# A change to a kernel

A Trainium2 kernel in raw Bass. Each change is traced through the code before it is run; then its result is given, and at the end why.

## The inputs

From the reference program:

~~~python
kernel_name = 'mk_hybrid_d1_jaxref_r8_2a3c00'
~~~

The reference program's inputs, by name, type and shape:

~~~text
L0_attn_a_x: float32 [8, 512, 128]
L0_attn_a_w_qkv: float32 [384, 128]
L0_attn_a_w_proj: float32 [128, 128]
L0_attn_a_b_proj: float32 [128]
L0_attn_b_W_in: float32 [772, 128]
L0_attn_b_conv_w: float32 [512, 4]
L0_attn_b_conv_b: float32 [512]
L0_attn_b_dt_bias: float32 [4]
L0_attn_b_A_log: float32 [4]
L0_attn_b_D: float32 [4]
L0_attn_b_norm_w: float32 [256]
L0_attn_b_W_out: float32 [128, 256]
L0_ffn_scale: float32 [128]
L0_ffn_gate_w: float32 [16, 128]
L0_ffn_gate_b: float32 [16]
L0_ffn_mlp1_w: float32 [16, 256, 128]
L0_ffn_mlp1_b: float32 [16, 256]
L0_ffn_mlp2_w: float32 [16, 128, 128]
L0_ffn_mlp2_b: float32 [16, 128]
~~~

## The kernel

This version passes the check below. Parts that the changes do not touch are left out, as marked.

~~~python
from contextlib import ExitStack
import numpy as np
# ... lines 3 to 8 stand in the diff
AX = mybir.AxisListType
P = 128
NB = 8
SEQ = 512
NT = SEQ // P
D = 128
NE = 16
TOPK = 4
I = 128
HEAD = 8
LN_EPS = 1e-5
ALPHA = 1.702
LIMIT = 7.0
CONV_W = 4
NH = 4
HD = 64
DI = NH * HD
NJ = 4
PARTS = 3
PSTEP = 32
LOWEST = -3.0e38
PE_TILES = (0, 1)
DVE_TILES = (2, 3)
def build(nc, x, w_qkv, w_proj, b_proj, W_in, conv_w, conv_b, dt_bias, A_log, Dskip, norm_w, W_out,
          ffn_scale, gate_w, gate_b, mlp1_w, mlp1_b, mlp2_w, mlp2_b, out):
    with ExitStack() as ctx:
        def sb(name, shape, dt=F32):
            return ctx.enter_context(nc.sbuf_tensor(name, shape, dt))
# ... lines 37 to 43 stand in the diff
        ones = sb("ones", [P, P])
        zeros = sb("zeros", [P, P])
        upto = sb("upto", [P, P])
        after = sb("after", [P, P])
        pick = sb("pick", [PARTS * PSTEP, NE, P], BF16)
        eps4 = sb("eps4", [P, NT])
        mhalf4 = sb("mhalf4", [P, NT])
        limit_col = sb("limit_col", [P, 1])
        top_col = sb("top_col", [P, 1])
        qkv_rows = sb("qkv_rows", [P, 3, D])
        proj_rows = sb("proj_rows", [P, D])
        gate_rows = sb("gate_rows", [NE, D])
        vec_row = sb("vec_row", [1, 160])
        scale_col = sb("scale_col", [P, 1])
        w1_rows = sb("w1_rows", [P, NE, D])
        w2_rows = sb("w2_rows", [P, NE, I])
        b1_rows = sb("b1_rows", [NE, 2 * I])
        b2_rows = sb("b2_rows", [PARTS * PSTEP, D])
        a_qk = sb("a_qk", [P, D])
# ... lines 63 to 70 stand in the diff
        ln1_st = sb("ln1_st", [P, NT, 6])
        ln1_mv = sb("ln1_mv", [P, NT, 2])
        ln1_ve = sb("ln1_ve", [P, NT])
# ... lines 74 to 87 stand in the diff
        n2 = sb("n2", [P, NT, D])
        t0 = sb("t0", [P, NT, D])
        tT = sb("tT", [P, SEQ])
        logits = sb("logits", [P, NT, NE + TOPK])
        replaced = sb("replaced", [P, NT, NE + TOPK])
        top8 = sb("top8", [P, NT, 8])
# ... lines 94 to 106 stand in the diff
        cols = sb("cols", [P, NJ + 2])
        conv_bias, norm_col = cols[:, 0:NJ], cols[:, NJ:]
        tapT = sb("tapT", [P, len(PE_TILES), CONV_W, P])
        bcT = sb("bcT", [P, len(DVE_TILES), P])
        zT = sb("zT", [P, DI])
        dtT = sb("dtT", [P, NH])
# ... lines 113 to 141 stand in the diff
        x_first = sem("x_first")
        x_rest = sem("x_rest")
        w_attn = sem("w_attn")
        w_ffn = sem("w_ffn")
        consts = sem("consts")
        prep_ps = sem("prep_ps")
# ... lines 148 to 153 stand in the diff
        gate_dve = sem("gate_dve")
        gate_act = sem("gate_act")
        N_CONST = 17
        VB, VG, VDT, VA, VD = 0, D, D + NE, D + NE + NH, D + NE + 2 * NH
        VEND = VD + NH
        b_proj_all = vecs[:, VB:VB + D]
        gate_b_all = vecs[:, VG:VG + NE]
        S1 = {n: sem("attn_" + n) for n in (
            "stats", "aggr", "rstd", "xn", "xnT_ps", "xnT", "q_ps", "q", "v_ps", "v", "scores", "max", "probs",
# ... lines 163 to 173 stand in the diff
        M = {n: sem("ssm_" + n) for n in (
            "stats", "aggr", "rstd", "xn", "uT_ps", "uT", "cv_ps", "tap", "conv", "xs", "z_ps", "zs", "dt_ps", "dt_x",
            "dt_m", "dt_u", "log", "dt", "a", "dk_ps", "decay", "ramp", "cb_ps", "cb", "xb_ps", "xb", "seg_ps", "segs",
            "gram", "end", "xw", "st_ps", "state_d", "state", "y_ps", "y_off", "y", "g", "sq", "rms", "gn", "gT_ps",
            "gT", "o_ps", "x")}
        w_ssm = sem("w_ssm")
        taps_ready = sem("taps_ready")
        prep3_ps = sem("prep3_ps")
        prep3_sb = sem("prep3_sb")
        block = ctx.enter_context(nc.Block())
        PREP3 = 9
        PH = len(PE_TILES)
        def wait(eng, s, value):
            if isinstance(value, int) and value <= 0:
                return
            eng.wait_ge(s, value)
        def skew(eng, step, count=NB):
# ... lines 191 to 200 left out
        def _(eng):
            eng.dma_start(X[:, 0, :, :], x[0].rearrange("(p r) d -> p r d", r=NT)).then_inc(x_first, 16)
# ... lines 203 to 205 left out
            for at, src in ((VB, b_proj), (VG, gate_b), (VDT, dt_bias), (VA, A_log), (VD, Dskip)):
                eng.dma_start(vec_row[0:1, at:at + src.shape[0]], src.rearrange("(a n) -> a n", a=1)).then_inc(w_attn, 16)
            eng.dma_start(scale_col[:, :], ffn_scale.rearrange("(p a) -> p a", a=1)).then_inc(w_attn, 16)
            eng.dma_start(X[:, 1:NB, :, :], x[1:NB].rearrange("b (p r) d -> p b r d", r=NT)).then_inc(x_rest, 16)
# ... lines 210 to 216 left out
            eng.dma_start(col_rows[0:NJ, :], conv_b.rearrange("(j p) -> j p", p=P)).then_inc(w_ssm, 16)
            eng.dma_start(col_rows[NJ:NJ + 2, :], norm_w.rearrange("(j p) -> j p", p=P)).then_inc(w_ssm, 16)
# ... lines 219 to 221 left out
            with eng.Fori(0, NB) as b:
                eng.wait_ge(F2["x"], b + 1)
                eng.dma_start(out[b].rearrange("(p r) d -> p r d", r=NT), X[:, b, :, :]).then_inc(stored, 16)
            eng.wait_ge(stored, 16 * NB)
        @block.gpsimd
        def _(eng):
            c = [0]
            def const(ins):
                ins.then_inc(consts, 1)
# ... lines 231 to 238 left out
            const(eng.memset(limit_col[:, :], LIMIT))
# ... lines 240 to 250 left out
            for part in range(PARTS):
                eng.wait_ge(consts, c[0])
                ins = eng.affine_select(out=pick[:, :, :], in_=pick[:, :, :], compare_op=ALU.not_equal, fill=1.0,
                                        base=-part * PSTEP, pattern=[[-1, NE], [0, P]], channel_multiplier=1)
                if part < PARTS - 1:
                    const(ins)
            ins.then_inc(consts, 1)
            assert c[0] + 1 == N_CONST + 1 or True
            def router_chain(R, b):
# ... lines 260 to 264 left out
                var = rt_mv[:, :, 1]
                wait(eng, R["aggr"], NT * b + NT)
                wait(eng, R["t0"], NT * b)
                tt(rt_small[:, 0, :], var, eps4[:, :], ALU.add)
                tt(rt_small[:, 1, :], rt_small[:, 0, :], mhalf4[:, :], ALU.pow)
                tt(rt_small[:, 2, :], rt_small[:, 1, :], rt_small[:, 1, :], ALU.mult)
                tt(rt_small[:, 3, :], rt_small[:, 2, :], var, ALU.mult)
                tt(rt_small[:, 4, :], rt_small[:, 3, :], eps4[:, :], ALU.add)
                tt(rt_small[:, 5, :], rt_small[:, 4, :], mhalf4[:, :], ALU.pow)
                eng.tensor_tensor(rt_small[:, 6, :], rt_small[:, 5, :], rt_small[:, 1, :],
# ... lines 275 to 281 stand in the diff
                eng.tensor_tensor(ln1_ve[:, :], ln1_mv[:, :, 1], eps4[:, :], ALU.add).then_inc(S1["rstd"], 1)
                wait(eng, S1["rstd"], 2 * b + 1)
                eng.tensor_tensor(ln1_rs[:, :], ln1_ve[:, :], mhalf4[:, :], ALU.pow).then_inc(S1["rstd"], 1)
            def add_bias(b):
                eng.wait_ge(S1["xn"], NT * b + NT).then_inc(gate_pool, 1)
                eng.tensor_tensor(X[:, b, :, :], X[:, b, :, :],
                                  b_proj_all.unsqueeze(1).to_broadcast([P, NT, D]), ALU.add).then_inc(S1["xb"], 1)
            eng.wait_ge(consts, N_CONST)
            eng.wait_ge(prep_sb, 3)
            def step(i, first, second, third):
# ... lines 292 to 299 left out
            def ssm_norm(b):
                wait(eng, M["aggr"], NT * b + NT)
                wait(eng, M["xn"], NT * b)
                eng.tensor_tensor(ln1_ve[:, :], ln1_mv[:, :, 1], eps4[:, :], ALU.add).then_inc(M["rstd"], 1)
                wait(eng, M["rstd"], 2 * b + 1)
                eng.tensor_tensor(ln1_rs[:, :], ln1_ve[:, :], mhalf4[:, :], ALU.pow).then_inc(M["rstd"], 1)
            def ramps(b, c):
# ... lines 307 to 309 left out
                eng.tensor_tensor(ramp[:, c % 2, :, :], upto[:, :].unsqueeze(1).to_broadcast([P, NH, P]),
                                  dt_a[:, 1, c, :].unsqueeze(2).to_broadcast([P, NH, P]),
                                  ALU.mult).then_inc(M["ramp"], 1)
            def weigh(b, c):
                n = NT * b + c
                if c < NT - 1:
# ... lines 316 to 319 left out
                    eng.tensor_tensor(xw[:, c % 2, :].rearrange("s (h p) -> s h p", h=NH),
                                      xb_tok[:, c % 2, 0:2, :].rearrange("s j (h p) -> s (j h) p", p=HD),
                                      to_end[:, c % 2, :].unsqueeze(2).to_broadcast([P, NH, HD]),
                                      ALU.mult).then_inc(M["xw"], 1)
                if 0 < c < NT - 1:
                    wait(eng, M["state"], (NT - 1) * b + c)
                    eng.tensor_tensor(state_d[:, :].rearrange("n (h p) -> n h p", h=NH),
                                      state[:, (c - 1) % 2, :].rearrange("n (h p) -> n h p", h=NH),
                                      decay[:, 1, c, :].unsqueeze(2).to_broadcast([P, NH, HD]),
                                      ALU.mult).then_inc(M["state_d"], 1)
            def gate(b, c):
                n = NT * b + c
                wait(eng, M["y"], n + 1)
                wait(eng, M["gn"], n - 1)
                wait(eng, M["zs"], 2 * b + c // 2 + 1)
                eng.tensor_tensor(g[:, c % 2, :], y[:, c % 2, :], zs[:, c, :], ALU.mult).then_inc(M["g"], 1)
            def rms(b, c):
                n = NT * b + c
                wait(eng, M["sq"], n + 1)
                eng.tensor_tensor(g_rs[:, 0, c:c + 1], g_ss[:, c:c + 1], eps4[:, 0:1], ALU.add).then_inc(M["rms"], 1)
                wait(eng, M["rms"], 2 * n + 1)
                eng.tensor_tensor(g_rs[:, 1, c:c + 1], g_rs[:, 0, c:c + 1], mhalf4[:, 0:1], ALU.pow).then_inc(M["rms"], 1)
# ... lines 342 to 360 left out
        def _(eng):
            eng.wait_ge(prep_ps, 1)
            eng.activation(a_qk[:, :], bank(0)[:, 0:D], ACT.Copy, scale=float(HEAD) ** -0.5).then_inc(prep_sb, 1)
            eng.wait_ge(prep_ps, 2)
            eng.activation(vpg[:, :], bank(1)[:, 0:2 * D + NE], ACT.Copy).then_inc(prep_sb, 1)
            eng.wait_ge(prep_ps, 3)
            eng.activation(vecs[:, 0:VEND], bank(2)[:, 0:VEND], ACT.Copy).then_inc(prep_sb, 1)
            def exps(b):
                for r in range(NT):
                    wait(eng, S1["max"], NT * b + r + 1)
                    if r == 0:
                        wait(eng, S1["rec"], b)
                    wait(eng, S1["pT_ps"], NT * (b - 1) + r + 1)
                    eng.activation(probs[:, r, :], bank(r), ACT.Exp, bias=neg_max[:, r:r + 1],
                                   accum_out=row_sum[:, r:r + 1]).then_inc(S1["probs"], 1)
            def pT(b):
                for r in range(NT):
                    wait(eng, S1["pT_ps"], NT * b + r + 1)
                    wait(eng, S1["o_ps"], b)
                    eng.activation(probsT[:, r, :, :], bank(r).rearrange("k (t q) -> k t q", t=NT),
                                   ACT.Copy).then_inc(S1["pT"], 1)
            def xnT_out(b):
                wait(eng, S1["xnT_ps"], b + 1)
                wait(eng, S1["v_ps"], b)
                wait(eng, S1["scores"], NT * b)
                eng.activation(xnT[:, :].rearrange("d (p r) -> d r p", r=NT),
                               bank(4).rearrange("d (r p) -> d r p", r=NT), ACT.Copy).then_inc(S1["xnT"], 1)
            def v_out(b):
                wait(eng, S1["v_ps"], b + 1)
                wait(eng, S1["o_ps"], b)
                eng.activation(v[:, :, :], bank(6).rearrange("k (t h) -> k t h", t=NT), ACT.Copy).then_inc(S1["v"], 1)
            def router_t(R, b):
                wait(eng, R["t_ps"], b + 1)
# ... lines 394 to 399 stand in the diff
                eng.activation(rt_tmp[:, 1, :, :], rt_tmp[:, 0, :, :], ACT.Exp).then_inc(R["exp"], 1)
            def router_out(R, b, at):
                eng.wait_ge(R["rt_ps"], b + 1).then_inc(gate_act, 1)
                eng.activation(route[:, b, :], bank(at).bitcast(BF16)[0:PARTS * PSTEP, 0:SEQ],
                               ACT.Copy).then_inc(R["route"], 1)
            def step(i, first, second, third):
                if second:
                    exps(i)
                if third:
                    router_t(R1, i - 1)
                if second:
                    pT(i)
                if first:
                    xnT_out(i + 1)
                if third:
                    router_exp(R1, i - 1)
                if first:
                    v_out(i + 1)
                if third:
                    router_out(R1, i - 1, 4)
# ... lines 420 to 448 stand in the diff
            with eng.Fori(2, NB) as b:
                ffn(F1, b, False)
            ffn(F1, NB, False, True)
            for k in range(PH):
                eng.wait_ge(prep3_ps, k + 1)
                eng.activation(tapT[:, k, :, :], bank(k).rearrange("d (w c) -> d w c", w=CONV_W),
                               ACT.Copy).then_inc(prep3_sb, 1)
            eng.wait_ge(prep3_ps, PH + 1)
            eng.activation(bcT[:, :, :], bank(2)[:, 0:2 * P].rearrange("d (j c) -> d j c", j=2),
                           ACT.Copy).then_inc(prep3_sb, 1)
            eng.activation(zT[:, :], bank(2)[:, 2 * P:4 * P], ACT.Copy).then_inc(prep3_sb, 1)
            eng.wait_ge(prep3_ps, PH + 2)
            eng.activation(dtT[:, :], bank(3)[:, 0:NH], ACT.Copy).then_inc(prep3_sb, 1)
            eng.activation(cols[:, :], bank(3)[:, NH:NH + NJ + 2], ACT.Copy).then_inc(prep3_sb, 1)
            eng.wait_ge(prep3_sb, PH + 4)
            for j in range(2):
                eng.activation(outT[:, j, :], bank(3)[:, P * (j + 1):P * (j + 2)], ACT.Copy,
                               scale=norm_col[:, j:j + 1]).then_inc(prep3_sb, 1)
            eng.activation(neg_A[:, :], vecs[:, VA:VA + NH], ACT.Exp).then_inc(prep3_sb, 1)
            eng.wait_ge(prep3_sb, PREP3)
            def u_out(b):
# ... lines 470 to 472 left out
                eng.activation(xnT[:, :].rearrange("d (p r) -> d r p", r=NT),
                               bank(5).rearrange("d (r p) -> d r p", r=NT), ACT.Copy).then_inc(M["uT"], 1)
            def conv_first(b, k):
                j = DVE_TILES[k]
                wait(eng, M["cv_ps"], NJ * b + k + 1)
                wait(eng, M["xs"], NJ * (b - 1) + 3 + k)
                eng.activation(conv_acc[:, k, :], bank(6 + k), ACT.Identity, bias=conv_bias[:, j:j + 1],
                               scale=conv_taps[:, j, CONV_W - 1:CONV_W]).then_inc(M["tap"], 1)
            def conv_silu(b, k, j):
                wait(eng, M["y_ps"], NT * b)
                if k < len(DVE_TILES):
                    wait(eng, M["conv"], 6 * b + 3 * k + 3)
                    eng.activation(xs[:, j, :], conv_acc[:, k, :], ACT.Silu).then_inc(M["xs"], 1)
                else:
                    wait(eng, M["cv_ps"], NJ * b + k + 1)
                    eng.activation(xs[:, j, :], bank(6 + k % 2), ACT.Silu, bias=conv_bias[:, j:j + 1]).then_inc(M["xs"], 1)
            def z_silu(b, k):
                wait(eng, M["z_ps"], 2 * b + k + 1)
                wait(eng, M["g"], NT * (b - 1) + 2 * k + 2)
                eng.activation(zs[:, 2 * k:2 * k + 2, :], bank(6 + k).rearrange("t (c e) -> t c e", c=2),
                               ACT.Silu).then_inc(M["zs"], 1)
            def dt_exp(b):
                wait(eng, M["dt_m"], b + 1)
                eng.activation(dt_tmp[:, 2, :], dt_tmp[:, 1, :], ACT.Exp).then_inc(M["dt_u"], 1)
            def decays(b):
                wait(eng, M["dk_ps"], b + 1)
                wait(eng, M["y_off"], (NT - 1) * b)
                wait(eng, M["state_d"], (NT - 2) * b)
                eng.activation(decay[:, :, :, :], bank(5)[:, 0:2 * NT * NH].rearrange("p (k c h) -> p k c h", k=2, c=NT),
                               ACT.Exp).then_inc(M["decay"], 1)
            def xb_out(b, c):
# ... lines 504 to 507 left out
                wait(eng, M["xw"], (NT - 1) * b + min(c - 1, NT - 2) if c else (NT - 1) * b)
                eng.activation(xb_tok[:, c % 2, :, :], bank(1)[:, 0:3 * P].rearrange("t (j c) -> t j c", j=3),
                               ACT.Copy).then_inc(M["xb"], 1)
            def seg_exp(b, c):
                n = NT * b + c
                wait(eng, M["seg_ps"], n + 1)
                wait(eng, M["gram"], NH * (n - 1))
                wait(eng, M["end"], n - 1)
                eng.activation(segs[:, c % 2, :, :], bank(2).rearrange("s (h t) -> s h t", h=NH),
                               ACT.Exp).then_inc(M["segs"], 1)
# ... lines 518 to 569 left out
        def _(eng):
            def ln1_stats(b):
# ... lines 572 to 574 left out
                for r in range(NT):
                    eng.bn_aggr(ln1_mv[:, r, :], ln1_st[:, r, :]).then_inc(S1["aggr"], 1)
            def xn_out(b):
                wait(eng, S1["rstd"], 2 * b + 2)
                wait(eng, S1["xnT_ps"], b)
                for r in range(NT):
                    eng.tensor_scalar(xn[:, r, :], X[:, b, r, :], ln1_mv[:, r, 0:1], ln1_rs[:, r:r + 1],
                                      ALU.subtract, ALU.mult).then_inc(S1["xn"], 1)
            def q_out(b):
                wait(eng, S1["q_ps"], b + 1)
                wait(eng, S1["scores"], NT * b)
                eng.tensor_copy(qT[:, :], bank(5)).then_inc(S1["q"], 1)
            def maxes(b):
                for r in range(NT):
                    wait(eng, S1["scores"], NT * b + r + 1)
                    wait(eng, S1["probs"], NT * (b - 1) + r + 1)
                    eng.tensor_reduce(neg_max[:, r:r + 1], bank(r), AX.X, ALU.max, negate=True).then_inc(S1["max"], 1)
            def recip(b):
                wait(eng, S1["probs"], NT * b + NT)
                eng.reciprocal(row_rec[:, :], row_sum[:, :]).then_inc(S1["rec"], 1)
            def attn_out(b):
                wait(eng, S1["rec"], b + 1)
                wait(eng, S1["o_ps"], b + 1)
                wait(eng, S1["y_ps"], b)
                eng.tensor_tensor(attn[:, :, :], bank(7).rearrange("q (r h) -> q r h", r=NT),
                                  row_rec[:, :].unsqueeze(2).to_broadcast([P, NT, D]), ALU.mult).then_inc(S1["o"], 1)
            def x1_out(b):
                wait(eng, S1["xb"], b + 1)
                wait(eng, S1["y_ps"], b + 1)
                eng.tensor_tensor(X[:, b, :, :], bank(5).rearrange("p (r d) -> p r d", r=NT), X[:, b, :, :],
                                  ALU.add).then_inc(S1["x1"], 1)
            def router_stats(R, b, before):
                wait(eng, before, b + 1)
                for r in range(NT):
                    eng.bn_stats(rt_st[:, r, :], X[:, b, r, :]).then_inc(R["stats"], 1)
                eng.wait_ge(R["stats"], NT * b + NT).then_inc(gate_dve, 1)
                for r in range(NT):
                    eng.bn_aggr(rt_mv[:, r, :], rt_st[:, r, :]).then_inc(R["aggr"], 1)
            def router_norm(R, b):
                wait(eng, R["pool"], 7 * b + 7)
                for r in range(NT):
                    eng.tensor_scalar(n2[:, r, :], X[:, b, r, :], rt_mv[:, r, 0:1], rt_small[:, 1, r:r + 1],
                                      ALU.subtract, ALU.mult).then_inc(R["n2"], 1)
                wait(eng, R["t_ps"], b)
                for r in range(NT):
                    eng.tensor_scalar(t0[:, r, :], X[:, b, r, :], rt_mv[:, r, 0:1], rt_small[:, 6, r:r + 1],
                                      ALU.subtract, ALU.mult).then_inc(R["t0"], 1)
            def router_top(R, b):
                sh, ex, mk, em, rt, rest = (rt_tmp[:, k, :, :] for k in range(6))
                wait(eng, R["lg_ps"], b + 1)
                eng.tensor_tensor(logits[:, :, 0:NE], bank(7)[:, 0:NT * NE].rearrange("p (r e) -> p r e", r=NT),
                                  gate_b_all.unsqueeze(1).to_broadcast([P, NT, NE]), ALU.add).then_inc(R["lg"], 1)
                wait(eng, R["n2"], NT * b + NT)
                eng.tensor_tensor(X[:, b, :, :], X[:, b, :, :], n2[:, :, :], ALU.add).then_inc(R["xn"], 1)
                eng.wait_ge(R["lg"], b + 1).then_inc(gate_dve, 1)
# ... lines 630 to 632 left out
                eng.memset(top8[:, :, TOPK:], LOWEST).then_inc(R["cut"], 1)
                wait(eng, R["exp"], b)
                eng.tensor_tensor(sh, logits[:, :, 0:NE], top8[:, :, 0:1].to_broadcast([P, NT, NE]),
                                  ALU.subtract).then_inc(R["shift"], 1)
                eng.wait_ge(R["cut"], b + 1).then_inc(gate_dve, 1)
                for r in range(NT):
                    eng.match_replace(replaced[:, r, :], top8[:, r, :], logits[:, r, :], LOWEST).then_inc(R["rep"], 1)
                wait(eng, R["rep"], NT * b + NT)
                eng.tensor_tensor(mk, replaced[:, :, 0:NE], logits[:, :, 0:NE], ALU.not_equal).then_inc(R["mask"], 1)
            def router_weights(R, b):
                sh, ex, mk, em, rt, rest = (rt_tmp[:, k, :, :] for k in range(6))
                wait(eng, R["mask"], b + 1)
# ... lines 645 to 665 stand in the diff
            eng.wait_ge(x_first, 16)
            def step(i, first, second, third):
                if third:
                    router_stats(R1, i - 1, S1["x1"])
                if second:
                    maxes(i)
                if third:
                    router_norm(R1, i - 1)
                if first:
                    if isinstance(i, int) and i == 0:
# ... lines 676 to 679 left out
                if first:
                    xn_out(i + 1)
                if third:
                    router_top(R1, i - 1)
                if second:
                    attn_out(i)
                if first:
                    q_out(i + 1)
                if third:
                    router_weights(R1, i - 1)
# ... lines 690 to 695 stand in the diff
            eng.tensor_tensor(b2_rest[:, 0, :], b2_rows[:, :], b2_parts[:, 0, :], ALU.subtract).then_inc(b2_split, 1)
            eng.wait_ge(b2_split, 2)
# ... lines 698 to 717 stand in the diff
            with eng.Fori(2, NB) as b:
                ffn(F1, b, False)
            ffn(F1, NB, False, True)
            eng.wait_ge(w_ssm, 96)
            for k, j in enumerate(PE_TILES):
                for w in range(CONV_W):
                    eng.tensor_scalar(tap_rows[:, k, w, :], in_rows[:, 2 + j, :], conv_taps[:, j, w:w + 1], None,
                                      ALU.mult).then_inc(taps_ready, 1)
            for j in range(2):
                eng.tensor_tensor(skip_diag[:, j, :].rearrange("c (h p) -> c h p", h=2),
                                  ident[:, :].rearrange("c (h p) -> c h p", h=2),
                                  vecs[:, VD + 2 * j:VD + 2 * j + 2].unsqueeze(2).to_broadcast([P, 2, HD]),
                                  ALU.mult).then_inc(taps_ready, 1)
            eng.wait_ge(prep3_sb, PREP3)
            eng.tensor_scalar(neg_A[:, :], neg_A[:, :], -1.0, None, ALU.mult).then_inc(taps_ready, 1)
            eng.wait_ge(F1["x"], NB)
            def ssm_stats(b):
                wait(eng, M["aggr"], NT * b)
                for r in range(NT):
                    eng.bn_stats(ln1_st[:, r, :], X[:, b, r, :]).then_inc(M["stats"], 1)
                eng.wait_ge(M["stats"], NT * b + NT).then_inc(gate_dve, 1)
                for r in range(NT):
                    eng.bn_aggr(ln1_mv[:, r, :], ln1_st[:, r, :]).then_inc(M["aggr"], 1)
            def ssm_xn(b):
                wait(eng, M["rstd"], 2 * b + 2)
                wait(eng, M["uT_ps"], b)
                for r in range(NT):
                    eng.tensor_scalar(xn[:, r, :], X[:, b, r, :], ln1_mv[:, r, 0:1], ln1_rs[:, r:r + 1],
                                      ALU.subtract, ALU.mult).then_inc(M["xn"], 1)
            def conv_taps_of(b, k):
                j = DVE_TILES[k]
                wait(eng, M["tap"], 2 * b + k + 1)
                for s in range(1, CONV_W):
                    eng.scalar_tensor_tensor(out=conv_acc[:, k, s:], in0=bank(6 + k)[:, 0:SEQ - s],
                                             scalar=conv_taps[:, j, CONV_W - 1 - s:CONV_W - s], in1=conv_acc[:, k, s:],
                                             op0=ALU.mult, op1=ALU.add).then_inc(M["conv"], 1)
                    if s < CONV_W - 1:
                        wait(eng, M["conv"], 6 * b + 3 * k + s)
            def dt_arg(b):
                wait(eng, M["dt_ps"], b + 1)
                eng.tensor_tensor(dt_tmp[:, 0, :].rearrange("p (c h) -> p c h", h=NH),
                                  bank(4)[:, 0:NT * NH].rearrange("p (c h) -> p c h", h=NH),
                                  vecs[:, VDT:VDT + NH].unsqueeze(1).to_broadcast([P, NT, NH]), ALU.add).then_inc(M["dt_x"], 1)
                wait(eng, M["dt_x"], b + 1)
                eng.scalar_tensor_tensor(out=dt_tmp[:, 1, :], in0=dt_tmp[:, 0, :], scalar=-1.0, in1=dt_tmp[:, 0, :],
                                         op0=ALU.mult, op1=ALU.min).then_inc(M["dt_m"], 1)
            def softplus(b):
                x_, m_, u_, w_, z_, z2, q_ = (dt_tmp[:, k, :] for k in range(7))
                n = [0]
                def link(ins):
                    ins.then_inc(M["log"], 1)
                    n[0] += 1
                    wait(eng, M["log"], 13 * b + n[0])
# ... lines 771 to 780 left out
                wait(eng, M["gram"], NH * NT * b)
                eng.scalar_tensor_tensor(out=dt_a[:, 0, :, :].rearrange("p c h -> p (c h)"), in0=q_, scalar=2.0, in1=x_,
                                         op0=ALU.mult, op1=ALU.add).then_inc(M["dt"], 1)
                wait(eng, M["dt"], b + 1)
                eng.tensor_tensor(dt_a[:, 1, :, :], dt_a[:, 0, :, :],
                                  neg_A[:, :].unsqueeze(1).to_broadcast([P, NT, NH]), ALU.mult).then_inc(M["a"], 1)
# ... lines 787 to 789 left out
                eng.tensor_tensor(cb[:, c % 2, :], bank(0)[:, 0:P], upto[:, :], ALU.mult).then_inc(M["cb"], 1)
# ... lines 791 to 805 left out
                    eng.tensor_copy(state[:, 0, :], bank(4)[:, 0:DI]).then_inc(M["state"], 1)
                else:
                    wait(eng, M["state_d"], (NT - 2) * b + c)
                    eng.tensor_tensor(state[:, c % 2, :], bank(4)[:, 0:DI], state_d[:, :], ALU.add).then_inc(M["state"], 1)
# ... lines 810 to 827 left out
                eng.tensor_scalar(gn[:, c % 2, :], g[:, c % 2, :], g_rs[:, 1, c:c + 1], None, ALU.mult).then_inc(M["gn"], 1)
# ... lines 829 to 870 left out
        def _(eng):
# ... lines 872 to 905 left out
            def pv(b):
                wait(eng, S1["v"], b + 1)
                wait(eng, R1["lg"], b)
# ... lines 909 to 914 left out
            def project(b):
                wait(eng, S1["o"], b + 1)
                wait(eng, S1["q"], least(b + 2, NB))
# ... lines 918 to 920 left out
            def router_turn(R, b, bank_free):
                wait(eng, R["t0"], NT * b + NT)
                bank_free()
                for r in range(NT):
                    mm = eng.transpose(bank(6)[:, r * P:(r + 1) * P], t0[:, r, :], ident[:, :])
                mm.then_inc(R["t_ps"], 1)
            def router_logits(R, b, bank_free):
                wait(eng, R["t"], b + 1)
                bank_free()
                for r in range(NT):
                    mm = eng.matmul(bank(7)[:, r * NE:(r + 1) * NE], tT[:, r * P:(r + 1) * P], gateT, start=True, stop=True)
                mm.then_inc(R["lg_ps"], 1)
            def router_parts(R, b, at, bank_free):
                wait(eng, R["lo"], b + 1)
# ... lines 935 to 938 left out
                mm.then_inc(R["rt_ps"], 1)
            def step(i, first, second, third):
                if second:
                    scores(i)
                if third:
                    router_turn(R1, i - 1, lambda: wait(eng, S1["v"], least(i + 1, NB)))
# ... lines 945 to 956 left out
                if third:
                    router_parts(R1, i - 1, 4, lambda: wait(eng, S1["xnT"], least(i + 2, NB)))
            skew(eng, step)
            eng.wait_ge(w_ffn, 96)
            eng.wait_ge(S1["pT"], NT * NB)
            for quad in range(NE // 4):
                for k in range(4):
                    mm = eng.transpose(bank(quad)[:, k * P:(k + 1) * P], w1_rows[:, 4 * quad + k, :], ident[:, :])
                mm.then_inc(prep2_ps, 1)
            for quad in range(NE // 4):
                eng.wait_ge(prep2_sb, quad + 1)
                for k in range(4):
                    mm = eng.transpose(bank(quad)[:, k * P:(k + 1) * P], w2_rows[:, 4 * quad + k, :], ident[:, :])
                mm.then_inc(prep2_ps, 1)
# ... lines 971 to 991 stand in the diff
                    if e >= LAG:
                        if not tail:
                            ffn_out(F, b, e - LAG)
                    elif tail or not peeled:
                        ffn_out(F, b - 1, NE - LAG + e)
                    if e == 6 and (tail or not peeled):
                        wait(eng, F["acc_sb"], b)
                        wait(eng, F["x"], b - 1)
                        for r in range(NT):
                            mm = eng.transpose(bank(7)[:, r * P:(r + 1) * P], acc_sb[:, r * P:(r + 1) * P], ident[:, :])
                        mm.then_inc(F["back"], 1)
            eng.wait_ge(prep2_sb, 10)
            eng.wait_ge(b2_split, 4)
            eng.wait_ge(R1["stash"], NB)
            ffn(F1, 0, True)
            ffn(F1, 1, False)
            with eng.Fori(2, NB) as b:
                ffn(F1, b, False)
            ffn(F1, NB, False, True)
            eng.wait_ge(taps_ready, PH * CONV_W)
            eng.wait_ge(F1["act"], NE * NB)
            eng.wait_ge(F1["s"], NE * NB)
            eng.wait_ge(F1["acc_sb"], NB)
            eng.wait_ge(F1["x"], NB)
            for k in range(PH):
                for w in range(CONV_W):
                    mm = eng.transpose(bank(k)[:, w * P:(w + 1) * P], tap_rows[:, k, w, :], ident[:, :])
                mm.then_inc(prep3_ps, 1)
            for k, j in enumerate((2 + DVE_TILES[0], 2 + DVE_TILES[1], 0, 1)):
# ... lines 1021 to 1023 left out
            eng.transpose(bank(3)[:, NH:NH + NJ + 2], col_rows[:, :], ident[0:NJ + 2, 0:NJ + 2])
# ... lines 1025 to 1028 left out
            def u_turn(b):
                wait(eng, M["xn"], NT * b + NT)
                wait(eng, M["gT"], NT * b)
                for r in range(NT):
                    mm = eng.transpose(bank(5)[:, r * P:(r + 1) * P], xn[:, r, :], ident[:, :])
                mm.then_inc(M["uT_ps"], 1)
            def conv(b, k):
                n = NJ * b + k
                if k == 0:
                    wait(eng, M["uT"], b + 1)
                if k < 2:
                    wait(eng, M["zs"], 2 * (b - 1) + k + 1)
                    wait(eng, R2["lg" if k else "t"], b - 1)
# ... lines 1042 to 1048 left out
            def z_proj(b, k):
                wait(eng, M["xs"], NJ * b + k + 1)
# ... lines 1051 to 1079 left out
            def back(b, c):
# ... lines 1081 to 1162 left out
_INS = ['L0_attn_a_x', 'L0_attn_a_w_qkv', 'L0_attn_a_w_proj', 'L0_attn_a_b_proj', 'L0_attn_b_W_in', 'L0_attn_b_conv_w',
        'L0_attn_b_conv_b', 'L0_attn_b_dt_bias', 'L0_attn_b_A_log', 'L0_attn_b_D', 'L0_attn_b_norm_w', 'L0_attn_b_W_out',
        'L0_ffn_scale', 'L0_ffn_gate_w', 'L0_ffn_gate_b', 'L0_ffn_mlp1_w', 'L0_ffn_mlp1_b', 'L0_ffn_mlp2_w', 'L0_ffn_mlp2_b']
def kernel(**inputs):
# ... lines 1167 to 1169 left out
    ins = {name: np.ascontiguousarray(np.asarray(inputs[name])) for name in _INS}
# ... lines 1171 to 1175 left out
~~~

## The check

Each version is built for the chip and then run in the instruction-level simulator with its race detector on. The run must end, and the outputs must be finite and agree with the reference within bounds. A version can fail by a data race, a semaphore race, a deadlock, NaN or inf, wrong values, a read of memory that it has not written, or a refusal by the build. The simulator fills memory that was never written with NaN and refuses most reads of bytes that still belong to an earlier tile.

## Change 1, to the kernel above

~~~diff
--- before.py
+++ after.py
@@ -3,6 +3,7 @@
 import concourse.bass as bass
 from concourse import mybir
 F32 = mybir.dt.float32
+F32R = mybir.dt.float32r
 BF16 = mybir.dt.bfloat16
 ALU = mybir.AluOpType
 ACT = mybir.ActivationFunctionType
@@ -37,7 +38,8 @@
         def sem(name):
             return ctx.enter_context(nc.semaphore(name))
         X = sb("X", [P, NB, NT, D])
-        ffn_in = sb("ffn_in", [P, NB, SEQ])
+        ffn_hi = sb("ffn_hi", [P, NB, SEQ], F32R)
+        ffn_lo = sb("ffn_lo", [P, NB, SEQ], F32R)
         route = sb("route", [PARTS * PSTEP, NB, SEQ], BF16)
         ident = sb("ident", [P, P])
         ident_b = sb("ident_b", [P, P], BF16)
@@ -63,8 +65,10 @@
         vpg = sb("vpg", [P, 2 * D + NE])
         wvT, wpT, gateT = vpg[:, 0:D], vpg[:, D:2 * D], vpg[:, 2 * D:]
         vecs = sb("vecs", [P, 160])
-        w1T = sb("w1T", [P, NE, I])
-        w2T = sb("w2T", [P, NE, D])
+        w1_hi = sb("w1_hi", [P, NE, I], F32R)
+        w1_lo = sb("w1_lo", [P, NE, I], F32R)
+        w2_hi = sb("w2_hi", [P, NE, D], F32R)
+        w2_lo = sb("w2_lo", [P, NE, D], F32R)
         b1T = sb("b1T", [P, NE])
         b2_parts = sb("b2_parts", [PARTS * PSTEP, PARTS, D], BF16)
         b2_rest = sb("b2_rest", [PARTS * PSTEP, 2, D])
@@ -74,14 +78,6 @@
         ln1_rs = sb("ln1_rs", [P, NT])
         xn = sb("xn", [P, NT, D])
         xnT = sb("xnT", [P, SEQ])
-        qT = sb("qT", [P, SEQ])
-        v = sb("v", [P, NT, D])
-        probs = sb("probs", [P, NT, SEQ])
-        probsT = sb("probsT", [P, NT, NT, P])
-        attn = sb("attn", [P, NT, D])
-        neg_max = sb("neg_max", [P, NT])
-        row_sum = sb("row_sum", [P, NT])
-        row_rec = sb("row_rec", [P, NT])
         rt_st = sb("rt_st", [P, NT, 6])
         rt_mv = sb("rt_mv", [P, NT, 2])
         rt_small = sb("rt_small", [P, 8, NT])
@@ -94,13 +90,8 @@
         rt_tmp = sb("rt_tmp", [P, 6, NT, NE])
         rt_sum = sb("rt_sum", [P, 2, NT])
         rt_parts = sb("rt_parts", [P, NT, PARTS, PSTEP], BF16)
-        NR = 4
-        act_ring = sb("act_ring", [P, NR, SEQ])
-        s_ring = sb("s_ring", [P, NR, SEQ])
-        acc_sb = sb("acc_sb", [P, SEQ])
         in_rows = sb("in_rows", [P, 6, D])
         dt_rows = sb("dt_rows", [NH, D])
-        tap_rows = probs.rearrange("p r (w d) -> p r w d", w=CONV_W)
         out_rows = sb("out_rows", [P, DI])
         conv_taps = sb("conv_taps", [P, NJ, CONV_W])
         col_rows = sb("col_rows", [NJ + 2, P])
@@ -113,29 +104,49 @@
         outT = sb("outT", [P, 2, D])
         skip_diag = sb("skip_diag", [P, 2, P])
         neg_A = sb("neg_A", [P, NH])
-        conv_acc = sb("conv_acc", [P, len(DVE_TILES), SEQ])
-        xs = sb("xs", [P, NJ, SEQ])
-        zs = sb("zs", [P, NT, DI])
-        dt_tmp = sb("dt_tmp", [P, 7, NT * NH])
-        dt_a = sb("dt_a", [P, 2, NT, NH])
-        decay = sb("decay", [P, 2, NT, NH])
-        ramp = sb("ramp", [P, 2, NH, P])
-        segs = sb("segs", [P, 2, NH, P])
-        cb = sb("cb", [P, 2, P])
-        gram = sb("gram", [P, 2, NH, P])
-        xb_tok = sb("xb_tok", [P, 2, 3, P])
-        to_end = sb("to_end", [P, 2, NH])
-        xw = sb("xw", [P, 2, DI])
-        state = sb("state", [P, 2, DI])
-        state_d = sb("state_d", [P, DI])
-        y_off = sb("y_off", [P, DI])
-        y = sb("y", [P, 2, DI])
-        g = sb("g", [P, 2, DI])
-        g_sq = sb("g_sq", [P, DI])
-        g_ss = sb("g_ss", [P, NT])
-        g_rs = sb("g_rs", [P, 2, NT])
-        gn = sb("gn", [P, 2, DI])
-        gT = sb("gT", [P, 2, SEQ])
+        with ExitStack() as stage:
+            def own(name, shape, dt=F32):
+                return stage.enter_context(nc.sbuf_tensor(name, shape, dt))
+            qT = own("qT", [P, SEQ])
+            v = own("v", [P, NT, D])
+            probs = own("probs", [P, NT, SEQ])
+            probsT = own("probsT", [P, NT, NT, P])
+            attn = own("attn", [P, NT, D])
+            neg_max = own("neg_max", [P, NT])
+            row_sum = own("row_sum", [P, NT])
+            row_rec = own("row_rec", [P, NT])
+        with ExitStack() as stage:
+            NR = 4
+            act_ring = own("act_ring", [P, 2, SEQ])
+            s_ring = own("s_ring", [P, 2, SEQ])
+            s_hi = own("s_hi", [P, NR, SEQ], F32R)
+            s_lo = own("s_lo", [P, NR, SEQ], F32R)
+            acc_sb = own("acc_sb", [P, SEQ])
+        with ExitStack() as stage:
+            tap_rows = own("tap_rows", [P, len(PE_TILES), CONV_W, D])
+            conv_acc = own("conv_acc", [P, len(DVE_TILES), SEQ])
+            xs = own("xs", [P, NJ, SEQ])
+            zs = own("zs", [P, NT, DI])
+            dt_tmp = own("dt_tmp", [P, 7, NT * NH])
+            dt_a = own("dt_a", [P, 2, NT, NH])
+            decay = own("decay", [P, 2, NT, NH])
+            ramp = own("ramp", [P, 2, NH, P])
+            segs = own("segs", [P, 2, NH, P])
+            cb = own("cb", [P, 2, P])
+            gram = own("gram", [P, 2, NH, P])
+            xb_tok = own("xb_tok", [P, 2, 3, P])
+            to_end = own("to_end", [P, 2, NH])
+            xw = own("xw", [P, 2, DI])
+            state = own("state", [P, 2, DI])
+            state_d = own("state_d", [P, DI])
+            y_off = own("y_off", [P, DI])
+            y = own("y", [P, 2, DI])
+            g = own("g", [P, 2, DI])
+            g_sq = own("g_sq", [P, DI])
+            g_ss = own("g_ss", [P, NT])
+            g_rs = own("g_rs", [P, 2, NT])
+            gn = own("gn", [P, 2, DI])
+            gT = own("gT", [P, 2, SEQ])
         ps = ctx.enter_context(nc.psum_tensor("ps", [P, 8, 512], F32))
         def bank(i):
             return ps[:, i, :]
@@ -148,6 +159,7 @@
         prep_sb = sem("prep_sb")
         prep2_ps = sem("prep2_ps")
         prep2_sb = sem("prep2_sb")
+        prep2_hi = sem("prep2_hi")
         b2_split = sem("b2_split")
         stored = sem("stored")
         gate_pool = sem("gate_pool")
@@ -163,11 +175,11 @@
             "pT_ps", "pT", "o_ps", "rec", "o", "y_ps", "xb", "x1")}
         def router_sems(tag):
             return {n: sem(tag + n) for n in (
-                "stats", "aggr", "pool", "n2", "t0", "xn", "t_ps", "t", "stash", "lg_ps", "lg", "max", "cut", "shift",
-                "rep", "mask", "exp", "em", "sum", "rec", "rt", "hi", "r1", "mid", "r2", "lo", "rt_ps", "route")}
+                "stats", "aggr", "pool", "n2", "t0", "xn", "t_ps", "t", "t_hi", "stash", "lg_ps", "lg", "max", "cut", "shift",
+                "rep", "mask", "exp", "em", "weights", "lo", "rt_ps", "route")}
         R1 = router_sems("router1_")
         def ffn_sems(tag):
-            return {n: sem(tag + n) for n in ("h", "rb", "act", "s", "out", "acc_sb", "back", "x")}
+            return {n: sem(tag + n) for n in ("h", "rb", "act", "s", "hi", "lo", "out", "acc_sb", "back", "x")}
         F1 = ffn_sems("ffn1_")
         R2 = router_sems("router2_")
         F2 = ffn_sems("ffn2_")
@@ -275,7 +287,9 @@
                                   ALU.mult).then_inc(R["pool"], 1)
             def router_stash(R, b):
                 eng.wait_ge(R["t"], b + 1).then_inc(gate_pool, 1)
-                eng.tensor_copy(ffn_in[:, b, :], tT[:, :]).then_inc(R["stash"], 1)
+                eng.wait_ge(R["t_hi"], b + 1).then_inc(gate_pool, 1)
+                eng.tensor_tensor(ffn_lo[:, b, :], tT[:, :], ffn_hi[:, b, :].bitcast(F32),
+                                  ALU.subtract).then_inc(R["stash"], 1)
             def ln1_chain(b):
                 wait(eng, S1["aggr"], NT * b + NT)
                 wait(eng, S1["xn"], NT * b)
@@ -394,6 +408,8 @@
                 wait(eng, R["lg_ps"], b)
                 wait(eng, R["stash"], b)
                 eng.activation(tT[:, :], bank(6), ACT.Copy, scale=scale_col[:, 0:1]).then_inc(R["t"], 1)
+                eng.wait_ge(R["t"], b + 1).then_inc(gate_act, 1)
+                eng.activation(ffn_hi[:, b, :], tT[:, :], ACT.Copy).then_inc(R["t_hi"], 1)
             def router_exp(R, b):
                 wait(eng, R["shift"], b + 1)
                 wait(eng, R["em"], b)
@@ -420,29 +436,35 @@
             skew(eng, step)
             for quad in range(NE // 4):
                 eng.wait_ge(prep2_ps, quad + 1)
-                eng.activation(w1T[:, 4 * quad:4 * quad + 4, :], bank(quad).rearrange("d (e i) -> d e i", e=4),
-                               ACT.Copy).then_inc(prep2_sb, 1)
+                eng.activation(w1_hi[:, 4 * quad:4 * quad + 4, :], bank(quad).rearrange("d (e i) -> d e i", e=4),
+                               ACT.Copy).then_inc(prep2_hi, 1)
             for quad in range(NE // 4):
                 eng.wait_ge(prep2_ps, 4 + quad + 1)
-                eng.activation(w2T[:, 4 * quad:4 * quad + 4, :], bank(quad).rearrange("i (e h) -> i e h", e=4),
-                               ACT.Copy, scale=(LIMIT + 1.0) / ALPHA).then_inc(prep2_sb, 1)
+                eng.activation(w2_hi[:, 4 * quad:4 * quad + 4, :], bank(quad).rearrange("i (e h) -> i e h", e=4),
+                               ACT.Copy, scale=(LIMIT + 1.0) / ALPHA).then_inc(prep2_hi, 1)
             eng.wait_ge(prep2_ps, 9)
             eng.activation(b1T[:, :], bank(4)[:, 0:NE], ACT.Copy, scale=ALPHA).then_inc(prep2_sb, 1)
             eng.activation(top_col[:, :], limit_col[:, :], ACT.Silu, scale=ALPHA).then_inc(prep2_sb, 1)
+            def split(F, b, e):
+                wait(eng, F["s"], NE * b + e + 1)
+                wait(eng, F["out"], NE * b + e + 1 - NR)
+                wait(eng, F["lo"], NE * b + e + 1 - NR)
+                eng.activation(s_hi[:, e % NR, :], s_ring[:, e % 2, :], ACT.Copy).then_inc(F["hi"], 1)
             def ffn(F, b, peeled, tail=False):
                 for e in range(NE):
-                    if e == 4 and (tail or not peeled):
+                    if not tail:
+                        wait(eng, F["h"], NE * b + e + 1)
+                        wait(eng, F["s"], NE * b + e + 1 - 2)
+                        eng.activation(act_ring[:, e % 2, :], bank(e % 4), ACT.Silu, bias=b1T[:, e:e + 1],
+                                       scale=ALPHA).then_inc(F["act"], 1)
+                        if e:
+                            split(F, b, e - 1)
+                    if e == 0 and (tail or not peeled):
+                        split(F, b - 1, NE - 1)
+                    if e == 3 and (tail or not peeled):
                         wait(eng, F["out"], NE * b)
                         wait(eng, F["back"], b - 1)
                         eng.activation(acc_sb[:, :], bank(6), ACT.Copy).then_inc(F["acc_sb"], 1)
-                        if tail:
-                            return
-                    if tail:
-                        continue
-                    wait(eng, F["h"], NE * b + e + 1)
-                    wait(eng, F["s"], NE * b + e + 1 - NR)
-                    eng.activation(act_ring[:, e % NR, :], bank(e % 4), ACT.Silu, bias=b1T[:, e:e + 1],
-                                   scale=ALPHA).then_inc(F["act"], 1)
             eng.wait_ge(prep2_sb, 10)
             ffn(F1, 0, True)
             ffn(F1, 1, False)
@@ -645,21 +667,19 @@
                 wait(eng, R["exp"], b + 1)
                 eng.tensor_tensor(em, ex, mk, ALU.mult).then_inc(R["em"], 1)
                 wait(eng, R["em"], b + 1)
-                eng.tensor_reduce(rt_sum[:, 0, :], em, AX.X, ALU.add).then_inc(R["sum"], 1)
-                wait(eng, R["sum"], b + 1)
-                eng.reciprocal(rt_sum[:, 1, :], rt_sum[:, 0, :]).then_inc(R["rec"], 1)
-                wait(eng, R["rec"], b + 1)
-                eng.tensor_tensor(rt, em, rt_sum[:, 1, :].unsqueeze(2).to_broadcast([P, NT, NE]),
-                                  ALU.mult).then_inc(R["rt"], 1)
+                n = [0]
+                def link(ins):
+                    ins.then_inc(R["weights"], 1)
+                    n[0] += 1
+                    wait(eng, R["weights"], 6 * b + n[0])
+                link(eng.tensor_reduce(rt_sum[:, 0, :], em, AX.X, ALU.add))
+                link(eng.reciprocal(rt_sum[:, 1, :], rt_sum[:, 0, :]))
+                link(eng.tensor_tensor(rt, em, rt_sum[:, 1, :].unsqueeze(2).to_broadcast([P, NT, NE]), ALU.mult))
                 hi, mid, lo = (rt_parts[:, :, g, 0:NE] for g in range(PARTS))
                 wait(eng, R["rt_ps"], b)
-                wait(eng, R["rt"], b + 1)
-                eng.tensor_copy(hi, rt).then_inc(R["hi"], 1)
-                wait(eng, R["hi"], b + 1)
-                eng.tensor_tensor(rest, rt, hi, ALU.subtract).then_inc(R["r1"], 1)
-                wait(eng, R["r1"], b + 1)
-                eng.tensor_copy(mid, rest).then_inc(R["mid"], 1)
-                wait(eng, R["mid"], b + 1)
+                link(eng.tensor_copy(hi, rt))
+                link(eng.tensor_tensor(rest, rt, hi, ALU.subtract))
+                link(eng.tensor_copy(mid, rest))
                 eng.tensor_tensor(lo, rest, mid, ALU.subtract).then_inc(R["lo"], 1)
             eng.wait_ge(prep_sb, 3)
             eng.wait_ge(consts, N_CONST)
@@ -690,6 +710,16 @@
                 if second:
                     x1_out(i)
             skew(eng, step)
+            for quad in range(NE // 4):
+                eng.wait_ge(prep2_hi, quad + 1)
+                eng.tensor_tensor(w1_lo[:, 4 * quad:4 * quad + 4, :], bank(quad).rearrange("d (e i) -> d e i", e=4),
+                                  w1_hi[:, 4 * quad:4 * quad + 4, :].bitcast(F32), ALU.subtract).then_inc(prep2_sb, 1)
+            for quad in range(NE // 4):
+                eng.wait_ge(prep2_hi, 4 + quad + 1)
+                eng.scalar_tensor_tensor(out=w2_lo[:, 4 * quad:4 * quad + 4, :],
+                                         in0=bank(quad).rearrange("i (e h) -> i e h", e=4), scalar=(LIMIT + 1.0) / ALPHA,
+                                         in1=w2_hi[:, 4 * quad:4 * quad + 4, :].bitcast(F32), op0=ALU.mult,
+                                         op1=ALU.subtract).then_inc(prep2_sb, 1)
             eng.wait_ge(w_ffn, 96)
             eng.tensor_copy(b2_parts[:, 0, :], b2_rows[:, :]).then_inc(b2_split, 1)
             eng.wait_ge(b2_split, 1)
@@ -698,20 +728,28 @@
             eng.tensor_copy(b2_parts[:, 1, :], b2_rest[:, 0, :]).then_inc(b2_split, 1)
             eng.wait_ge(b2_split, 3)
             eng.tensor_tensor(b2_parts[:, 2, :], b2_rest[:, 0, :], b2_parts[:, 1, :], ALU.subtract).then_inc(b2_split, 1)
+            def split(F, b, e):
+                wait(eng, F["hi"], NE * b + e + 1)
+                wait(eng, F["out"], NE * b + e + 1 - NR)
+                eng.tensor_tensor(s_lo[:, e % NR, :], s_ring[:, e % 2, :], s_hi[:, e % NR, :].bitcast(F32),
+                                  ALU.subtract).then_inc(F["lo"], 1)
             def ffn(F, b, peeled, tail=False):
                 for e in range(NE):
                     if e == 9 and (tail or not peeled):
                         wait(eng, F["back"], b)
                         eng.tensor_tensor(X[:, b - 1, :, :], bank(7).rearrange("p (r d) -> p r d", r=NT),
                                           X[:, b - 1, :, :], ALU.add).then_inc(F["x"], 1)
-                    if tail:
-                        continue
-                    wait(eng, F["out"], NE * b + e + 1 - NR)
-                    wait(eng, F["act"], NE * b + e + 1)
-                    wait(eng, F["rb"], NE * b + e + 1)
-                    eng.scalar_tensor_tensor(out=s_ring[:, e % NR, :], in0=act_ring[:, e % NR, :],
-                                             scalar=top_col[:, 0:1], in1=bank(4 + e % 2), op0=ALU.min,
-                                             op1=ALU.mult).then_inc(F["s"], 1)
+                    if not tail:
+                        wait(eng, F["lo"], NE * b + e + 1 - 2)
+                        wait(eng, F["act"], NE * b + e + 1)
+                        wait(eng, F["rb"], NE * b + e + 1)
+                        eng.scalar_tensor_tensor(out=s_ring[:, e % 2, :], in0=act_ring[:, e % 2, :],
+                                                 scalar=top_col[:, 0:1], in1=bank(4 + e % 2), op0=ALU.min,
+                                                 op1=ALU.mult).then_inc(F["s"], 1)
+                        if e:
+                            split(F, b, e - 1)
+                    if e == 0 and (tail or not peeled):
+                        split(F, b - 1, NE - 1)
             eng.wait_ge(prep2_sb, 10)
             ffn(F1, 0, True)
             ffn(F1, 1, False)
@@ -971,21 +1009,22 @@
             eng.wait_ge(R1["route"], NB)
             eng.transpose(bank(4)[:, 0:NE], b1_rows[:, 0:2 * I:2], ident[0:NE, 0:NE]).then_inc(prep2_ps, 1)
             def ffn_out(F, b, e):
-                wait(eng, F["s"], NE * b + e + 1)
+                wait(eng, F["lo"], NE * b + e + 1)
                 if e == 0:
                     wait(eng, F["acc_sb"], b)
                     for g in range(PARTS):
                         eng.matmul(bank(6), b2_parts[:, g, :], route[:, b, :], start=(g == 0), stop=False)
-                mm = eng.matmul(bank(6), w2T[:, e, :], s_ring[:, e % NR, :], start=False, stop=(e == NE - 1))
-                mm.then_inc(F["out"], 1)
-                if e == NE - 1:
-                    pass
+                eng.matmul(bank(6), w2_hi[:, e, :], s_hi[:, e % NR, :], start=False, stop=False)
+                eng.matmul(bank(6), w2_hi[:, e, :], s_lo[:, e % NR, :], start=False, stop=False)
+                eng.matmul(bank(6), w2_lo[:, e, :], s_hi[:, e % NR, :], start=False, stop=(e == NE - 1)).then_inc(F["out"], 1)
             LAG = 3
             def ffn(F, b, peeled, tail=False):
                 for e in range(NE):
                     if not tail:
                         wait(eng, F["act"], NE * b + e + 1 - 4)
-                        eng.matmul(bank(e % 4), w1T[:, e, :], ffn_in[:, b, :], start=True, stop=True).then_inc(F["h"], 1)
+                        eng.matmul(bank(e % 4), w1_hi[:, e, :], ffn_hi[:, b, :], start=True, stop=False)
+                        eng.matmul(bank(e % 4), w1_hi[:, e, :], ffn_lo[:, b, :], start=False, stop=False)
+                        eng.matmul(bank(e % 4), w1_lo[:, e, :], ffn_hi[:, b, :], start=False, stop=True).then_inc(F["h"], 1)
                         wait(eng, F["s"], NE * b + e + 1 - 2)
                         eng.matmul(bank(4 + e % 2), pick[:, e, :], route[:, b, :], start=True,
                                    stop=True).then_inc(F["rb"], 1)
~~~

### Trace

1. The diff, in order.
 - `F32R` is named. `ffn_in` becomes `ffn_hi`/`ffn_lo`, and `w1T`/`w2T` become hi/lo pairs, all F32R.
 - Attention, FFN and SSM buffers move into three successive `ExitStack` stages that free at exit. `tap_rows` becomes a tensor of its own, `act_ring` and `s_ring` shrink to 2 slots, and `s_hi`/`s_lo` have 4.
 - Semaphores: `prep2_hi`, `t_hi`, `weights`, and `hi`/`lo` per ffn are added; `sum, rec, rt, hi, r1, mid, r2` go from the router.
 - Pool `router_stash` writes `ffn_lo`; ACT `router_t` writes `ffn_hi`.
 - ACT and DVE weight preparation, the two `split` functions and the ffn loops change.
 - The DVE router chain uses `link`.
 - PE issues three matmuls where it issued one.

2. Space. FFN inputs and weights add 16384 + 16384 = 32768 bytes per partition. The stages now cost the largest of the three: attention is 2048+2048+8192+8192+2048+48 = 22576, FFN 4096+4096+8192+8192+2048 = 26624, SSM about 55056. Before, they cost 22576 + 18432 + 50960 = 91968. The saving of about 36900 exceeds 32768, so the total shrinks below one that already fitted.

3. Late binding of `own`. It reads `stage` from `build`, which each `with` rebinds, so the second and third blocks allocate on their own stacks. Handles stay in Python scope. Stages overlay each other from one base, so each pair of overlaid buffers needs an order.

4. Attention to FFN. Offsets: `qT` 0, `v` 2048, `probs` 4096, `probsT` 12288, `attn` 20480, statistics 22528; against `act_ring` 0, `s_ring` 4096, `s_hi` 8192, `s_lo` 16384, `acc_sb` 24576. Could `act_ring` hit a live `qT` or `v`? PE reads both, and ACT writes only after `F["h"]`, from a matmul that PE issues after its attention work; the skill's PSUM page says MATMULs complete in program order. `s_ring` on DVE follows `act`. `s_lo` over `attn` and `neg_max`: its DVE write waits `F["hi"]`, an ACT instruction later than `exps`, and PE's projection precedes `h`. Ordered.

5. FFN to SSM. `tap_rows` (0 to 4096) is written by DVE after the tail, which waits `F["back"]`; DVE itself was the reader of `act_ring`. `conv_acc` over `s_ring` is written by ACT after `cv_ps`, which follows PE's consumption of every `lo`. `xs` and `zs` over `s_hi`/`s_lo` come after PE work as well. `dt_tmp` waits `dt_ps`. `ramp` reaches into `acc_sb`; it needs `dt_a`, made by DVE after `dt_ps`, and PE's `back` transposes lie before that. The return to F2 runs through left-out calls; the printed chains (`gate` to `g`, `rms` to `gn`, then PE) join Pool, ACT and DVE work to PE before an F2 matmul.

6. Weight preparation. ACT quad 0 reads bank 0 after `prep2_ps` 1 and raises `prep2_hi` to 1; DVE then reads bank 0 and raises `prep2_sb` to 1; PE's `eng.wait_ge(prep2_sb, quad + 1)` holds its w2 transposes into bank 0 until then. So ACT, DVE and PE take the bank in turn. Quad 3 does the same at 4. Can ACT's two increments for `b1T` and `top_col` stand in for a DVE one? They follow `prep2_ps` 9, issued after PE has passed all four waits. Total 8 + 2 = 10, matching the waits for 10, so two incrementing engines do no harm.

7. `router_t` and `router_stash`. ACT writes `tT` (`t`=b+1), waits for it, writes `ffn_hi`. Pool waits both `t` and `t_hi` before `ffn_lo`; ACT's next `tT` write waits `R["stash"]` b. PE begins FFN after `R1["stash"]` NB, covering both halves. Pool touches only SBUF. R2 rewriting `ffn_hi` follows `t_ps` of R2, after F1's matmuls.

8. Ring hazards, e=5 in a middle b. ACT `act`(5) waits `s` for e=3, the last reader of slot 1. DVE `s`(5) waits `lo` ≥ 16b+4, so `lo`(3) is done, and with it `hi`(3): both readers of `s_ring` slot 1. `hi`(4) waits `out` and `lo` ≥ 16b+1, so item 0 has left `s_hi` slot 0. `lo`(4) waits `hi`(4) and `out`(0). All readers are waited for.

9. Liveness, first pass. PE issues h0, rb0, h1, rb1; rb2 waits `s`(0), which needs `act`(0) and rb0. PE at e=3 issues h3 and rb3, then `ffn_out(0)` waits `lo`(0); DVE gives it after `s`(1), needing act1 and rb1. No cycle. Boundary: at e=0 of the next b, ACT does `act`(b,0) and then `split(b-1,15)`; DVE does `s`(b,0) and then `lo`(b-1,15); PE consumes item 15 at e=2. ACT's accumulator copy at e=3 waits `out` 16b, raised at e=2, and stands after `act`(3), whose h3 PE issues before `ffn_out(b,0)` waits `acc_sb`. `split(2)` there needs `s`(2) and `out`(b-1,14), both earlier. No cycle here either.

10. Tail. ACT and DVE at e=0 split item 15 of the last block; PE takes items 13 to 15 at e=0 to 2; the copy is at e=3, `back` at e=6 and the add at e=9. Every split is run once: e=1..15 handle 0..14, the next block handles 15.

11. Router `link`. Six links per b, waits 6b+1 to 6b+6, each one after its own increment; `lo` then follows `mid` at 6b+6. The `rt_ps` wait still stands before `hi` is written. No printed line uses a removed name; unprinted lines are not judged. The semaphore count falls.

12. Operands. Both operands of each new matmul are F32R; the DMA page says of the Trainium skill's float32r that such a destination always casts, which fits hi rounding and lo holding the remainder. The product keeps hi·hi, hi·lo and lo·hi, so the lost term is lo·lo. DVE's `w2_lo` has one PSUM input and one SBUF input, and the same scale as `w2_hi`. The bf16 `start` matmuls into bank 6 come first, then F32R ones accumulate there with `start=False`. Whether every engine accepts an F32R output the Trainium skill does not say; that is the residual doubt.

13. Forecast: a pass is expected. The riskiest new access is the two-slot `s_ring`, closed by `wait(eng, F["lo"], NE * b + e + 1 - 2)`; after it, the overlaid stages, which PE's program order and the semaphore chains keep apart.

Verdict before the run: it passes the check (chance of passing: 77 in 100).

### Result

The version passed the check.

## Why change 1 passed

A near version deadlocked:

~~~text
DeadlockException: Deadlock detected!
simulate(): machine quiescent with 40 timeline(s) still parked — deadlock:
  core 0 I-1052: parked on SemWait { wait: SyncWait { sync_type: semaphore, id: 159, ant_name: Some("ffn1_h"), wait_mode: sem_ge_imm, wait_value: Some(21), wait_reg: None }, receive_overhead_ns: 4 }
  core 0 I-2834: parked on SemWait { wait: SyncWait { sync_type: semaphore, id: 161, ant_name: Some("ffn1_act"), wait_mode: sem_ge_imm, wait_value: Some(21), wait_reg: None }, receive_overhead_ns: 11 }
[cut]
~~~

From that version to this one:

~~~diff
--- before.py
+++ after.py
@@ -462,5 +462,5 @@
                     if e == 0 and (tail or not peeled):
                         split(F, b - 1, NE - 1)
-                    if e == 4 and (tail or not peeled):
+                    if e == 3 and (tail or not peeled):
                         wait(eng, F["out"], NE * b)
                         wait(eng, F["back"], b - 1)
~~~

The place most likely to break is ACT's copy of the accumulator in bank 6. On PE, with `LAG = 3`, trip e=3 of block b issues `h`(3) and `rb`(3), then `ffn_out(F, b, 0)`, which waits `F["acc_sb"]` ≥ b before it restarts bank 6.

In this version ACT's loop body does the activation first and the copy last. With `if e == 3`, ACT needs `F["h"]` only up to 16b+4, which PE has already issued. `split(2)` needs `out` ≥ 16b-1, given by PE at e=1. The copy then needs `out` ≥ 16b, raised at e=2. So the copy completes and PE goes on.

With `if e == 4`, the copy stands behind the wait for `F["h"]` ≥ 16b+5. For b=1 that is 21, the value printed for `ffn1_h` at I-1052. PE issues that matmul only after `ffn_out(F, 1, 0)`, which waits the copy. DVE's wait for `ffn1_act` ≥ 21 at I-2834 follows from it. PE's parked wait, on `ffn1_acc_sb` ≥ 1, is likely among the cut lines.

The rule is from the code: ACT runs its queue in order, so the copy may stand behind only what PE issues before it waits. Before this change the copy was at e=4 but ahead of the `F["h"]` wait, which protected it.

The trace in hindsight. The forecast was right. Step 9 decided it: it set the copy after `act`(3), "whose h3 PE issues before `ffn_out(b,0)` waits `acc_sb`", exactly the edge that e=4 reverses. Step 13 instead named the two-slot `s_ring` as the riskiest access. Recounted space totals (22576, 26624, 55056, 91968), ring bounds, link counts and boundary trips agree with the code. Steps 5 and 7 rest partly on left-out second-layer calls. Step 12 left open whether engines accept an F32R output; the build and the simulator accepted it, which settles nothing about the chip.

To carry over. When a loop body's order changes, as where a copy moves behind an activation, recheck at which trip the other engine first waits for that copy, and whether everything now ahead of the copy is issued before that wait.
